# A change to a kernel

A Trainium2 kernel in raw Bass. Each change is traced through the code before it is run; then its result is given, and at the end why.

## The inputs

The reference program's inputs, by name, type and shape:

~~~text
L0_attn_x: float32 [8, 512, 256]
L0_attn_Wq: float32 [256, 256]
L0_attn_bq: float32 [256]
L0_attn_Wk: float32 [256, 256]
L0_attn_bk: float32 [256]
L0_attn_Wv: float32 [256, 256]
L0_attn_bv: float32 [256]
L0_ffn_gate_w: float32 [8, 256]
L0_ffn_gate_b: float32 [8]
L0_ffn_rms_w: float32 [8]
L0_ffn_w1: float32 [8, 256, 512]
L0_ffn_b1: float32 [8, 512]
L0_ffn_w2: float32 [8, 512, 256]
L0_ffn_b2: float32 [8, 256]
L1_attn_Wq: float32 [256, 16, 64]
L1_attn_Wkv_down: float32 [256, 64]
L1_attn_Wk_up: float32 [64, 16, 64]
L1_attn_Wv_up: float32 [64, 16, 64]
L1_attn_Wout: float32 [16, 64, 256]
L1_ffn_attention_mask: float32 [4, 1, 1024, 1024]
L1_ffn_position_ids: int32 [4, 1024]
L1_ffn_router_w: float32 [256, 1]
L1_ffn_router_b: float32 [1]
L1_ffn_wq: float32 [256, 256]
L1_ffn_wk: float32 [256, 256]
L1_ffn_wv: float32 [256, 256]
L1_ffn_wo: float32 [256, 256]
L1_ffn_w1: float32 [256, 1024]
L1_ffn_w2: float32 [1024, 256]
L1_ffn_ln1: float32 [256]
L1_ffn_ln2: float32 [256]
~~~

## The kernel

This version passes the check below. Parts that the changes do not touch are left out, as marked.

~~~python
from contextlib import ExitStack
import numpy as np
import concourse.bass as bass
from concourse import mybir
F32 = mybir.dt.float32
F16 = mybir.dt.float16
I32 = mybir.dt.int32
U32 = mybir.dt.uint32
ALU = mybir.AluOpType
ACT = mybir.ActivationFunctionType
AX = mybir.AxisListType
P = 128
BATCH, SEQ, D = 8, 512, 256
TILES = SEQ // P
# ... lines 15 to 21 left out
WS = 16.0
RSQRT_STEPS = 11
LN_COLUMN_STEPS = 7 + RSQRT_STEPS
HEAD_STEPS = 106
NORM_CONSTANTS = (0.5, 0.25, 1.0 / D, LN_EPS, -0.5, 1.5)
VARIANCE_STEPS, NEWTON_STEPS = 10, 12
NORM_STEPS = TILES + VARIANCE_STEPS + 2 + NEWTON_STEPS + TILES
LN_STEPS = TILES + LN_COLUMN_STEPS + 1
GATE_STEPS = 5 + RSQRT_STEPS + 8
STAGES = 2 * BATCH
# ... lines 32 to 48 left out
def layernorm_stats(dve, step, x4, stats):
    for t in range(TILES):
        dve.bn_stats(stats[:, t, :], x4[:, t, :]).then_inc(step, 1)
def layernorm_variance(dve, step, at, stats, col, var):
    twice_mean, gap, squares, mean = (col[:, i, :] for i in range(4))
    dve.wait_ge(step, at)
    dve.tensor_tensor(twice_mean, stats[:, :, 1], stats[:, :, 4], ALU.add).then_inc(step, 1)
    dve.tensor_tensor(gap, stats[:, :, 1], stats[:, :, 4], ALU.subtract).then_inc(step, 1)
    dve.tensor_tensor(squares, stats[:, :, 2], stats[:, :, 5], ALU.add).then_inc(step, 1)
# ... lines 58 to 62 left out
    dve.scalar_tensor_tensor(var, gap, 0.25, squares, ALU.mult, ALU.add).then_inc(step, 1)
def layernorm_columns(dve, step, at, stats, col, var, rstd, tmp):
    layernorm_variance(dve, step, at, stats, col, var)
    rsqrt_newton(dve, step, at + 7, var, rstd, tmp)
def layernorm_apply(dve, step, at, x4, y4, col, rstd):
    mean = col[:, 3, :]
    dve.wait_ge(step, at)
    for t in range(TILES):
        dve.tensor_scalar(y4[:, t, :], x4[:, t, :], mean[:, t:t + 1], rstd[:, t:t + 1],
                          ALU.subtract, ALU.mult).then_inc(step, 1)
def pool_variance(pool, step, at, stats, col, const, var, minus_half):
# ... lines 74 to 76 left out
    pool.tensor_tensor(twice_mean, stats[:, :, 1], stats[:, :, 4], ALU.add).then_inc(step, 1)
    pool.tensor_tensor(gap, stats[:, :, 1], stats[:, :, 4], ALU.subtract).then_inc(step, 1)
    pool.tensor_tensor(squares, stats[:, :, 2], stats[:, :, 5], ALU.add).then_inc(step, 1)
# ... lines 80 to 87 left out
    pool.tensor_tensor(var, gap, squares, ALU.add).then_inc(step, 1)
    pool.wait_ge(step, at + 9)
    pool.tensor_tensor(minus_half, var, minus, ALU.mult).then_inc(step, 1)
# ... lines 91 to 105 left out
def split_matmul(pe, out, w_hi, w_lo, v_hi, v_lo, first, final):
    pe.matmul(out, w_hi, v_hi, start=first, stop=False)
# ... lines 108 to 110 left out
LATENT = 64
MLA_HEADS, MLA_DIM = 16, 64
MLA_PAIRS = MLA_HEADS // 2
BLOCKED = -1.0e30
M_SCALE, INV_SCALE = 64.0, 256.0
GROUP_HEADS = 4
LEAD = 8
RING = LEAD
# ... lines 119 to 124 left out
PV_BANK = (7, 2)
class LatentSources:
    def __init__(self, nc, stack, program, io):
        def sb(name, shape, dt=F32):
            return stack.enter_context(nc.sbuf_tensor(f"latent_{name}", shape, dt, side="right"))
        def sem(name):
            return program.enter_context(nc.semaphore(f"latent_{name}"))
# ... lines 132 to 134 left out
        self.wout = self.stage[:, KD:2 * KD, :].rearrange("p a n -> p (a n)").rearrange("p (m d) -> p m d", m=MLA_PAIRS)
        kv = sb("kv", [P, MLA_HEADS * MLA_DIM])
        self.wk, self.wv = kv[0:LATENT, :], kv[LATENT:P, :]
        self.down = sb("down", [P, KD, LATENT])
# ... lines 139 to 147 left out
class RouterEarly:
    BATCHES = BATCH - 1
    COLS = BATCHES * TILES
    STATS_AT, COLUMNS_AT = COLS, COLS + LN_COLUMN_STEPS + 1
    def __init__(self, nc, stack):
# ... lines 153 to 156 left out
        self.stats = sb("stats", [P, BATCH * TILES, 6])
        self.ln_col = sb("ln_col", [P, 4, BATCH * TILES])
        self.var = sb("var", [P, BATCH * TILES])
        self.rstd = sb("rstd", [P, BATCH * TILES])
        self.newton = sb("newton", [P, BATCH * TILES])
# ... lines 162 to 165 left out
    def batch_stats(self, dve, step, x, b):
        for t in range(TILES):
            dve.bn_stats(self.stats[:, TILES * b + t, :], x[:, b, t, :]).then_inc(step, 1)
    def columns(self, dve, step, at, lo, hi):
        layernorm_columns(dve, step, at, self.stats[:, lo:hi, :], self.ln_col[:, :, lo:hi], self.var[:, lo:hi],
                          self.rstd[:, lo:hi], self.newton[:, lo:hi])
        dve.wait_ge(step, at + LN_COLUMN_STEPS)
        dve.scalar_tensor_tensor(self.shift[:, lo:hi], self.ln_col[:, 3, lo:hi], -1.0, self.rstd[:, lo:hi], ALU.mult,
                                 ALU.mult).then_inc(step, 1)
    def weigh(self, dve, step, at, x, col, scratch, slots):
# ... lines 176 to 178 left out
        dve.scalar_tensor_tensor(scratch[:, col % slots, :], x[:, b, t, :], self.ln_col[:, 3, col:col + 1],
                                 self.router[:, :], ALU.subtract, ALU.mult,
                                 accum_out=self.w_col[:, b, t:t + 1]).then_inc(step, 1)
def expert_and_head_layers(nc, keep, x, ident, early, sources, io):
    with ExitStack() as ctx:
        def sb(name, shape, dt=F32):
            return ctx.enter_context(nc.sbuf_tensor(name, shape, dt))
        def sem(name):
            return keep.enter_context(nc.semaphore(name))
# ... lines 188 to 209 left out
        for e in range(EXPERTS):
            cols = slice(e * EXPERT_HID, (e + 1) * EXPERT_HID)
            chunks.append((io["w1"][e].rearrange("(k p) h -> p k h", p=P), (KD, EXPERT_HID),
                           w1_hi[:, :, cols], w1_lo[:, :, cols]))
            rows = slice(e * EXPERT_HID // P, (e + 1) * EXPERT_HID // P)
# ... lines 215 to 230 left out
        def split_chunk_head(act, c):
            act.wait_ge(slot_in[c % SLOTS], 16 * (c // SLOTS + 1))
            if c == V_CHUNK:
                for k in range(KD):
                    last = act.activation(by_dim(chunks[c][2], k), staged_values(k), ACT.Copy, scale=WS)
                last.then_inc(chunk_head, 1)
                return
            act.activation(chunks[c][2], staged(c), ACT.Copy, scale=WS).then_inc(chunk_head, 1)
        def split_chunk_tail(dve, c):
            dve.wait_ge(chunk_head, c + 1)
            if c == V_CHUNK:
                for k in range(KD):
                    last = dve.scalar_tensor_tensor(by_dim(chunks[c][3], k), staged_values(k), WS,
                                                    by_dim(chunks[c][2], k), ALU.mult, ALU.subtract)
                last.then_inc(chunk_tail, 1)
                return
            dve.scalar_tensor_tensor(chunks[c][3], staged(c), WS, chunks[c][2], ALU.mult,
                                     ALU.subtract).then_inc(chunk_tail, 1)
# ... lines 249 to 276 left out
        stats = sb("stats", [P, TILES, 6])
        ln_col = sb("ln_col", [P, 4, TILES])
        var = sb("var", [P, TILES])
        rstd = sb("rstd", [P, TILES])
        newton = sb("newton", [P, TILES])
# ... lines 282 to 299 left out
        norm_step = sem("norm_step")
# ... lines 301 to 374 left out
        def pe_stage(pe, n, freed):
            odd, first, last_stage = n % 2, n == 0, n == STAGES - 1
            def up(ht):
                if ht == 0:
                    pe.wait_ge(y_split, y_split_at(n))
                if first and ht % (EXPERT_HID // P) == 0:
                    pe.wait_ge(chunk_tail, 2 * (ht // (EXPERT_HID // P) + 1))
                if not (first and ht < 4):
                    pe.wait_ge(gelu_done, 2 * (n * HID_TILES + ht - 3))
                cols = slice(ht * P, (ht + 1) * P)
# ... lines 385 to 388 left out
            def down(ht):
                if ht == 0 and not first:
                    pe.wait_ge(acc_out, 2 * n)
                pe.wait_ge(tail_done, n * HID_TILES + ht + 1)
                for k in range(KD):
                    cols = slice(k * P, (k + 1) * P)
# ... lines 395 to 400 left out
            for ht in range(HID_TILES):
# ... lines 402 to 405 left out
                if ht == 0 and not first:
# ... lines 407 to 456 left out
        def copy_acc(act, n):
            act.wait_ge(down_done, n * HID_TILES)
            for k in range(KD):
                act.activation(acc_sb[:, k, :], acc[:, k, :], ACT.Identity, bias=b2_sum[:, k:k + 1],
                               scale=1.0 / WS).then_inc(acc_out, 1)
        def add_stage(dve, n, batch):
            dve.wait_ge(acc_turned, n)
            dve.wait_ge(gate_step, n * GATE_STEPS)
            for t in range(TILES):
                xt = x[:, batch, t, :]
                dve.scalar_tensor_tensor(xt, turn_rows[:, t, :], half_gain[:, t:t + 1], xt,
                                         ALU.mult, ALU.add).then_inc(x_added, 1)
        def gate_logits(act, n):
            act.wait_ge(logit_done, n + 1)
            act.activation(logit_rows[:, :], turn[0:EXPERTS, 0, :], ACT.Identity, bias=gate_bias[:, 0:1],
                           scale=1.0 / WS).then_inc(gate_step, 1)
# ... lines 473 to 488 left out
        def gate_shift(dve, at, r, mx, wide):
# ... lines 490 to 498 left out
            dve.tensor_tensor(logit[:, :, :], logit[:, :, :], mx.unsqueeze(2).to_broadcast(wide),
                              ALU.subtract).then_inc(gate_step, 1)
# ... lines 501 to 511 left out
        def split_turned(dve, hi, lo, turned, count, split, at):
# ... lines 513 to 516 left out
            for k in range(KD):
                dve.tensor_tensor(lo[:, k, :], turn[:, k, :], hi[:, k, :], ALU.subtract).then_inc(split, 1)
        def rows_qkv(dve, j, t):
            at = HEAD_STEPS * j + tile_at(t)
            dve.wait_ge(qkv_done, TILES * j + t + 1)
            dve.scalar_tensor_tensor(qk[:, :], turn[:, 0, :], 1.0 / WS, qkv_bias[:, 0:2 * D],
                                     ALU.mult, ALU.add).then_inc(head_step, 1)
            dve.scalar_tensor_tensor(v_rows[:, t, :].rearrange("p (d j) -> p d j", d=HEAD_DIM),
                                     turn[:, 1, 0:D].rearrange("p (d j) -> p d j", d=HEAD_DIM), 1.0 / WS,
# ... lines 526 to 537 left out
            dve.tensor_tensor(out[:, :, :, 0], r[0], r[1], ALU.subtract).then_inc(head_step, 1)
# ... lines 539 to 551 left out
        def half_rows(i):
            return slice(i * HALF * HEADS, (i + 1) * HALF * HEADS)
        def score_shift(dve, j, i):
# ... lines 555 to 559 left out
            dve.tensor_tensor(score[:, rows, :], score[:, rows, :],
                              s_col[:, 0, rows].unsqueeze(2).to_broadcast([P, HALF * HEADS, HEADS]),
                              ALU.subtract).then_inc(head_step, 1)
# ... lines 563 to 589 left out
        def normalise(dve, q, batch, part):
            at = LN_STEPS * q + TILES
            if part == 0:
                layernorm_stats(dve, norm_step, x[:, batch, :, :], stats)
            else:
                if q > 0:
                    dve.wait_ge(normed, TILES * q)
                layernorm_columns(dve, norm_step, at, stats, ln_col, var[:, :], rstd[:, :], newton[:, :])
                dve.wait_ge(norm_step, LN_STEPS * (q + 1) - 1)
                dve.scalar_tensor_tensor(shift[:, :], ln_col[:, 3, :], -1.0, rstd[:, :], ALU.mult,
                                         ALU.mult).then_inc(norm_step, 1)
        def apply_norm(act, q, batch):
            act.wait_ge(norm_step, LN_STEPS * (q + 1))
            for t in range(TILES):
                act.activation(y[:, t, :], x[:, batch, t, :], ACT.Identity, bias=shift[:, t:t + 1],
                               scale=rstd[:, t:t + 1]).then_inc(normed, 1)
        def pool_stage(pool, n):
            odd, first, last_stage = n % 2, n == 0, n == STAGES - 1
            for ht in range(HID_TILES):
# ... lines 609 to 611 left out
                if not (first and ht < GBUF):
                    pool.wait_ge(down_done, n * HID_TILES + ht - GBUF + 1)
                pool.tensor_tensor(g_lo[:, g, :], g_full[:, g, :], g_hi[:, g, :],
                                   ALU.subtract).then_inc(tail_done, 1)
                for b in range(BATCH):
                    if due == z_slot[b] + 5:
                        pool.wait_ge(z_split, SPLIT_STEPS * b + COPY_STEPS)
                        for k in range(KD):
                            pool.tensor_tensor(z_lo[:, k, :], turn_full[:, k, :], z_hi[:, k, :],
                                               ALU.subtract).then_inc(z_split, 1)
                if ht == NEXT_AT + LAG + 1 and not last_stage:
                    pool.wait_ge(y_split, y_split_at(n) + COPY_STEPS)
                    for k in range(KD):
                        pool.tensor_tensor(y_lo[:, 1 - odd, k, :], turn_full[:, k, :], y_hi[:, 1 - odd, k, :],
                                           ALU.subtract).then_inc(y_split, 1)
# ... lines 627 to 656 left out
        def dve_stage(dve, n):
            odd, first, last_stage = n % 2, n == 0, n == STAGES - 1
            if first:
                split_turned(dve, y_hi[:, 0, :, :], y_lo[:, 0, :, :], y_turned, 1, y_split, 0)
            for ht in range(HID_TILES):
                slot = n * HID_TILES + ht
                for c in chunks_at(ht) if first else ():
                    split_chunk_tail(dve, c)
                if ht == 1 and not first:
# ... lines 666 to 680 left out
                if not last_stage and ht == PREP_AT:
                    if first:
# ... lines 683 to 687 left out
        def act_stage(act, n):
            odd, first, last_stage = n % 2, n == 0, n == STAGES - 1
            if not first:
                copy_acc(act, n)
            for ht in range(HID_TILES):
# ... lines 693 to 695 left out
                if not (first and ht < GBUF):
                    act.wait_ge(down_done, n * HID_TILES + ht - GBUF + 1)
                for out in (g_full, g_hi):
                    act.activation(out[:, g, :], hid[:, ht % 4, :], ACT.Gelu, bias=b1_col[:, ht:ht + 1],
                                   scale=1.0 / WS).then_inc(gelu_done, 1)
                for c in chunks_at(ht) if first else ():
# ... lines 702 to 753 left out
        def small_copies(dve):
# ... lines 755 to 757 left out
            dve.tensor_scalar(gate_t[:, :, :], small[:, 128:128 + KD * EXPERTS].rearrange("p (k e) -> p k e", k=KD),
                              WS, None, ALU.mult).then_inc(small_out, 1)
# ... lines 760 to 762 left out
            dve.tensor_tensor(gate_lo[:, :, :], gate_t[:, :, :], gate_hi[:, :, :], ALU.subtract).then_inc(small_out, 1)
# ... lines 764 to 818 left out
ROWS = 64
# ... lines 820 to 829 left out
class LatentWeights:
    def __init__(self, nc, stack):
        def sb(name, shape, dt=F32):
            return stack.enter_context(nc.sbuf_tensor(f"mla_{name}", shape, dt))
        self.a_hi = sb("a_hi", [P, KD, MLA_HEADS, LATENT], F16)
        self.a_lo = sb("a_lo", [P, KD, MLA_HEADS, LATENT], F16)
        self.b_hi = sb("b_hi", [P, MLA_PAIRS, D], F16)
        self.b_lo = sb("b_lo", [P, MLA_PAIRS, D], F16)
        self.down_hi = sb("down_hi", [P, KD, 2, LATENT], F16)
        self.down_lo = sb("down_lo", [P, KD, 2, LATENT], F16)
# ... lines 840 to 842 left out
        self.spread = sb("spread", [P, MLA_HEADS, LATENT], F16)
        self.norm_const = sb("norm_const", [P, len(NORM_CONSTANTS), TILES])
class LatentFold:
    FIRST_BANK = 3
    def __init__(self, nc, stack, sem, ps, ident, sources, weights):
        def sb(name, shape, dt=F32):
            return stack.enter_context(nc.sbuf_tensor(f"fold_{name}", shape, dt))
        self.ps, self.ident, self.to = ps, ident, weights
# ... lines 851 to 854 left out
        self.wq_t = sb("wq_t", [P, MLA_PAIRS, D])
        self.wk_t = sb("wk_t", [P, MLA_PAIRS, 2, LATENT])
        self.wv_t = sb("wv_t", [P, MLA_PAIRS, 2, LATENT])
        self.spread_f = sb("spread_f", [P, MLA_HEADS, LATENT])
        self.block_f = sb("block_f", [P, 2, P])
        self.a_full = sb("a_full", [P, 2, KD, 2, LATENT])
# ... lines 861 to 869 left out
    def turn(self, pe):
        ps, first = self.ps, self.FIRST_BANK
        for i, (w, there) in enumerate(((self.wk, self.k_in), (self.wv, self.v_in))):
            pe.wait_ge(there, 16)
            for m in range(MLA_PAIRS):
                last = pe.transpose(ps[:, first + i, m * LATENT:(m + 1) * LATENT], w[:, m * P:(m + 1) * P],
                                    self.ident[i * LATENT:(i + 1) * LATENT, i * LATENT:(i + 1) * LATENT])
            last.then_inc(self.turned, 1)
        pe.wait_ge(self.q_in, 16)
        for m in range(MLA_PAIRS):
            if m == 6:
                pe.wait_ge(self.turn_out, 2)
            bank = first + (2, 3, 4, 0)[m // 2]
            for k in range(KD):
                at = (m % 2) * D + k * P
                last = pe.transpose(ps[:, bank, at:at + P], self.wq[:, k, m * P:(m + 1) * P], self.ident[:, :])
            if m % 2 == 1:
                last.then_inc(self.turned, 1)
    def bank(self, m):
        return self.FIRST_BANK + m % 4
    def fold(self, pe, m):
# ... lines 891 to 895 left out
        bank = self.bank(m)
        for k in range(KD):
            pe.matmul(self.ps[:, bank, k * P:(k + 1) * P], self.wq_t[:, m, k * P:(k + 1) * P],
                      self.wk_t[:, m, :, :].rearrange("p i c -> p (i c)"), start=True, stop=True)
        pe.matmul(self.ps[:, bank, D:2 * D], self.wv_t[:, m, :, :].rearrange("p i c -> p (i c)"), self.wout[:, m, :],
                  start=True, stop=True).then_inc(self.folded, 1)
    def turned_copies(self, act):
        act.wait_ge(self.cleared, 2)
        for n, w in enumerate((self.wk_t, self.wv_t)):
            act.wait_ge(self.turned, n + 1)
            for i in range(2):
                rows = slice(i * MLA_DIM, (i + 1) * MLA_DIM)
                act.activation(w[rows, :, i, :], self.ps[rows, self.FIRST_BANK + n, :].rearrange("p (m c) -> p m c", c=LATENT),
# ... lines 909 to 913 left out
    def folded_copies(self, act, m):
# ... lines 915 to 917 left out
        act.activation(self.b_full[:, m % 2, :], self.ps[:, self.bank(m), D:2 * D], ACT.Copy, scale=WS)
        act.activation(self.a_full[:, m % 2, :, :, :].rearrange("p k i c -> p (k i c)"), self.ps[:, self.bank(m), 0:D],
                       ACT.Copy, scale=WS).then_inc(self.fold_out, 1)
# ... lines 921 to 923 left out
    def constants(self, pool):
# ... lines 925 to 929 left out
        for n, base in enumerate((0, -32)):
            pool.wait_ge(made, 2 + n)
            pool.affine_select(out=self.spread_f[:, :, :], in_=self.spread_f[:, :, :], compare_op=ALU.not_equal,
                               fill=1.0 / INV_SCALE, base=base, pattern=[[-1, MLA_HEADS], [0, LATENT]],
# ... lines 934 to 944 left out
        pool.tensor_scalar(self.down[:, :, :], self.down[:, :, :], WS, None, ALU.mult).then_inc(self.down_step, 1)
# ... lines 946 to 949 left out
        for i in range(2):
            pool.tensor_tensor(to.down_lo[:, :, i, :], self.down[:, :, :], to.down_hi[:, :, i, :], ALU.subtract)
    def split(self, pool, m):
        to, slot = self.to, m % 2
# ... lines 954 to 956 left out
        pool.tensor_copy(to.b_hi[:, m, :], self.b_full[:, slot, :]).then_inc(self.split_step, 1)
        pool.wait_ge(self.split_step, 4 * m + 2)
        pool.tensor_tensor(a_lo, self.a_full[:, slot, :, :, :], a_hi, ALU.subtract).then_inc(self.split_step, 1)
        pool.tensor_tensor(to.b_lo[:, m, :], self.b_full[:, slot, :], to.b_hi[:, m, :],
                           ALU.subtract).then_inc(self.split_step, 1)
def routed_layer(nc, keep, tag, x, ident, early, io, out=None, sources=None, latent=None):
    with ExitStack() as ctx:
        def sb(name, shape, dt=F32):
            return ctx.enter_context(nc.sbuf_tensor(f"{tag}_{name}", shape, dt))
        def sem(name):
            return keep.enter_context(nc.semaphore(f"{tag}_{name}"))
        ps = ctx.enter_context(nc.psum_tensor(f"{tag}_ps", [P, 8, 512], F32))
# ... lines 969 to 983 left out
        with ExitStack() as part:
# ... lines 985 to 995 left out
            rstd, shift = early.rstd, early.shift
            weights_in = sem("weights_in")
            made = tsem("made")
            norm_step = tsem("norm_step")
# ... lines 1000 to 1008 left out
            COLUMNS_AT = TILES + LN_COLUMN_STEPS + 1
# ... lines 1010 to 1012 left out
            with nc.Block() as block:
# ... lines 1014 to 1024 left out
                def _(pool):
# ... lines 1026 to 1036 left out
                    if fold is not None:
                        fold.constants(pool)
                        for m in range(MLA_PAIRS):
                            fold.split(pool, m)
                @block.vector
                def _(dve):
                    early.batch_stats(dve, norm_step, x, early.BATCHES)
                    early.columns(dve, norm_step, TILES, early.COLS, ALL_TILES)
                    dve.wait_ge(norm_step, COLUMNS_AT)
# ... lines 1046 to 1049 left out
                    dve.tensor_tensor(flat_w, flat_w, rstd[:, :], ALU.mult).then_inc(weigh_step, 1)
# ... lines 1051 to 1097 left out
                def _(pe):
# ... lines 1099 to 1107 left out
                    if fold is not None:
                        for m in range(FOLDS_FIRST, MLA_PAIRS):
# ... lines 1110 to 1118 left out
                def _(act):
                    if fold is not None:
                        fold.turned_copies(act)
                    for b in range(BATCH):
                        if b == early.BATCHES:
                            act.wait_ge(norm_step, COLUMNS_AT)
                        if fold is not None:
                            fold.folded_copies(act, b)
                        for t in range(TILES):
                            col = TILES * b + t
                            act.activation(y[:, b, t, 0:D], x[:, b, t, :], ACT.Identity, bias=shift[:, col:col + 1],
                                           scale=rstd[:, col:col + 1])
# ... lines 1131 to 1169 left out
        zeroed = sem("zeroed")
# ... lines 1171 to 1215 left out
        def angles(dve):
# ... lines 1217 to 1223 left out
            for i, quarter in enumerate((0.0, 0.25)):
# ... lines 1225 to 1229 left out
                dve.tensor_scalar(k, k, ROUND, None, ALU.subtract).then_inc(ang_step, 1)
# ... lines 1231 to 1252 left out
        def half_cols(a):
            return slice(a * HALF_COLS, (a + 1) * HALF_COLS)
# ... lines 1255 to 1305 left out
        def scores(pe, pr):
# ... lines 1307 to 1311 left out
            for m in range(BLOCKS):
                for i in range(2):
                    toks = slice(i * ROWS, (i + 1) * ROWS)
                    for c in range(4):
                        rows = slice(32 * c, 32 * c + HEAD_DIM)
                        last = pe.matmul(ps[toks, S_BANK + c, m * ROWS:(m + 1) * ROWS],
                                         qk_t[rows, pr, m, toks], qk_t[rows, pr, BLOCKS + m, toks],
# ... lines 1319 to 1376 left out
        def put(pe, b):
# ... lines 1378 to 1381 left out
            rows = slice(i * ROWS, (i + 1) * ROWS)
# ... lines 1383 to 1387 left out
        def rotate(dve, pr):
# ... lines 1389 to 1402 left out
            for a in range(2):
                own = slice(a * HEADS, (a + 1) * HEADS)
                parts = [r[m][:, own, :].rearrange("p (c m) i -> p c m i", c=4) for m in range(4)]
                out = qk[:, pr % 2, a, :, :, :].rearrange("p m c d -> p c m d")
                dve.tensor_tensor(out[:, :, :, 0:half], parts[0], parts[1], ALU.subtract).then_inc(rot_step, 1)
# ... lines 1408 to 1412 left out
        def mask_own(dve, pr):
            dve.wait_ge(mask_picked, pr + 1)
            for i in range(2):
                own = slice(i * ROWS, (i + 1) * ROWS)
                dve.tensor_copy(mask_sel[own, pr, :], ps[own, 2, own]).then_inc(mask_done, 1)
        def softmax_shift(dve, pr):
# ... lines 1419 to 1432 left out
            dve.tensor_tensor(sv, sv, mx.unsqueeze(2).to_broadcast([P, HEADS, ROWS]), ALU.subtract).then_inc(s_step, 1)
# ... lines 1434 to 1448 left out
        with nc.Block() as block:
            @block.gpsimd
            def _(pool):
                pool.memset(v_blk[:, :, :, :, :], 0.0).then_inc(zeroed, 1)
                pool.memset(qk[:, :, :, :, :, :], 0.0).then_inc(zeroed, 1)
# ... lines 1454 to 1513 left out
            def _(dve):
# ... lines 1515 to 1530 left out
                dve.wait_ge(zeroed, 2)
# ... lines 1532 to 1545 left out
                def pass_by(b):
                    for t in range(TILES):
                        xt = x[:, b, t, :]
                        dve.scalar_tensor_tensor(xt, y[:, b, t, 0:D], stay[:, t, b:b + 1], xt,
                                                 ALU.mult, ALU.add).then_inc(passed, 1)
                def processed(pr):
# ... lines 1552 to 1560 left out
                    dve.tensor_tensor(proc_lo[:, pr, :], proc[:, pr, :], proc_hi[:, pr, :],
                                      ALU.subtract).then_inc(proc_step, 1)
# ... lines 1563 to 1601 left out
            def _(act):
# ... lines 1603 to 1650 left out
                act.wait_ge(zeroed, 1)
# ... lines 1652 to 1663 left out
def latent_attention_layer(nc, keep, x, ident, early, latent):
    with ExitStack() as ctx:
        def sb(name, shape, dt=F32):
            return ctx.enter_context(nc.sbuf_tensor(f"mla_{name}", shape, dt))
        def sem(name):
            return keep.enter_context(nc.semaphore(f"mla_{name}"))
        ps = ctx.enter_context(nc.psum_tensor("mla_ps", [P, 8, 512], F32))
        a_hi, a_lo, b_hi, b_lo = latent.a_hi, latent.a_lo, latent.b_hi, latent.b_lo
# ... lines 1672 to 1674 left out
        val_hi = sb("val_hi", [P, 2, TILES, P], F16)
        val_lo = sb("val_lo", [P, 2, TILES, P], F16)
        key_top = sb("key_top", [P, 2, SEQ], F16)
        q_lo = sb("q_lo", [P, RING, SEQ], F16)
        inv_hl = sb("inv_hl", [P, SEQ], F16)
# ... lines 1680 to 1682 left out
        stats = sb("stats", [P, TILES, 6])
        ln_col = sb("ln_col", [P, 4, TILES])
        var = sb("var", [P, TILES])
        minus_half = sb("minus_half", [P, TILES])
        rstd = sb("rstd", [P, TILES])
        newton = sb("newton", [P, TILES])
# ... lines 1689 to 1696 left out
        p_lo = sb("p_lo", [P, 2, KEY_COLS], F16)
        o = sb("o", [P, 2, MLA_PAIRS, SEQ])
        o_hi = sb("o_hi", [P, MLA_PAIRS, SEQ], F16)
        o_lo = sb("o_lo", [P, MLA_PAIRS, SEQ], F16)
        weighed = sb("weighed", [P, 4, D])
        sum_row = sb("sum_row", [1, SUM_SLOTS, SEQ])
        sums = sb("sums", [P, 2, SEQ // SUM_ROWS])
        inv = sb("inv", [P, SEQ // SUM_ROWS])
# ... lines 1705 to 1710 stand in the diff
        lat_step = sem("lat_step")
        lat_turned = sem("lat_turned")
        val_out = sem("val_out")
        q_done = sem("q_done")
        q_head = sem("q_head")
        q_twin = [[sem(f"q_twin{i}{j}") for j in range(2)] for i in range(2)]
        q_copied = sem("q_copied")
        q_tail = sem("q_tail")
        s_done = sem("s_done")
        s_rest = sem("s_rest")
        s_max = sem("s_max")
# ... lines 1722 to 1725 left out
        exp_done = sem("exp_done")
        p_tail = sem("p_tail")
        pv_done = sem("pv_done")
        pv_out = sem("pv_out")
# ... lines 1730 to 1732 left out
        spread_done = sem("spread_done")
        scaled = sem("scaled")
        o_head = sem("o_head")
        o_tail = sem("o_tail")
        out_done = sem("out_done")
        x_added = sem("x_added")
        early_step = sem("early_step")
        H = MLA_HEADS
# ... lines 1741 to 1746 stand in the diff
            return (b + h // H, h % H, b * H + h)
        def group_of(b, h):
            if (h + LEAD - 3) % GROUP_HEADS != GROUP_HEADS - 1:
                return None
            last_b, last_h, _ = head_of(b, h + LEAD - 3)
            return (last_b, last_h // GROUP_HEADS) if exists(last_b) else None
        GROUPS = H // GROUP_HEADS
        def stream(engine, step):
            for b in (-1, 0):
                for h in range(H):
                    step(engine, b, b % 2, h)
            with engine.Fori(0, (BATCH - 2) // 2) as two:
                for i in range(2):
                    for h in range(H):
                        step(engine, 2 * two + (1 + i), (1 + i) % 2, h)
            for b in (BATCH - 1, BATCH):
                for h in range(H):
# ... lines 1764 to 1766 left out
            out = flat[:, QUERY_AT[t]:QUERY_AT[t] + (t + 1) * P]
            pe.matmul(out, q_hi[:, h % RING, t * P:(t + 1) * P], key_hl[:, slot, 0:(t + 1) * P], start=True, stop=False)
            return pe.matmul(out[:, t * P:(t + 1) * P], ident_b[:, :], block_q[:, :], start=False, stop=True)
        def queries_read(pe, b, h):
            n = b * H + h + LEAD + h % 2
            if not isinstance(n, int):
                pe.wait_ge(q_copied, n)
            elif n > 0:
# ... lines 1775 to 1784 stand in the diff
                toks = slice(t * P, (t + 1) * P)
                for m in range(MLA_PAIRS):
                    pe.matmul(ps[:, other_bank, 0:D], o_hi[:, m, toks], b_hi[:, m, :], start=(m == 0), stop=False)
                    pe.matmul(ps[:, other_bank, 0:D], o_hi[:, m, toks], b_lo[:, m, :], start=False, stop=False)
                    last = pe.matmul(ps[:, other_bank, 0:D], o_lo[:, m, toks], b_hi[:, m, :], start=False,
                                     stop=(m == MLA_PAIRS - 1))
                last.then_inc(out_done, 1)
            if exists(before) and SPREAD_AT <= h < SPREAD_AT + MLA_PAIRS:
                m = h - SPREAD_AT
                if exists(b):
                    pe.wait_ge(pv_out, 2 * n)
                pe.wait_ge(inv_put, 32 * b)
                if m > 1:
# ... lines 1798 to 1803 stand in the diff
            hb, hh, hn = head_of(b, h + 1)
            if exists(hb):
                if not isinstance(hn, int) or hn > 0:
                    pe.wait_ge(exp_done, 2 * hn)
                if hh % GROUP_HEADS == 0:
                    g = hh // GROUP_HEADS
                    pe.wait_ge(q_tail, hn + GROUP_HEADS)
                    pe.wait_ge(m_put[g % 2], 16 * (hb * (GROUPS // 2) + g // 2 + 1))
                for t in range(TILES):
                    at = 3 * 512 + KEY_AT[t]
                    cols, toks = SEQ - t * P, slice(t * P, (t + 1) * P)
                    pe.matmul(flat[:, at:at + cols], key_hl[:, (slot + (h + 1) // H) % 2, toks],
                              q_hi[:, hh % RING, t * P:], start=True, stop=False)
                    pe.matmul(flat[:, at:at + cols], key_top[:, (slot + (h + 1) // H) % 2, toks],
                              q_lo[:, hh % RING, t * P:], start=False, stop=False)
# ... lines 1819 to 1823 left out
            if group is not None:
                gb, g = group
                pe.wait_ge(s_max, TILES * (gb * H + (g + 1) * GROUP_HEADS))
# ... lines 1827 to 1830 left out
            if exists(after) and h in (*TURN_AT, LATENT_AT, VALUE_AT):
                queries_read(pe, b, h)
            if exists(after) and h in TURN_AT:
                k = TURN_AT.index(h)
                if k == 0:
                    pe.wait_ge(norm_step, NORM_STEPS * (after + 1))
                else:
                    pe.wait_ge(y_split, 2 * KD * after + 2 * k)
# ... lines 1839 to 1841 left out
            if exists(after) and h == LATENT_AT:
                pe.wait_ge(y_split, 2 * KD * (after + 1))
# ... lines 1844 to 1848 left out
            if exists(after) and h == VALUE_AT:
                pe.wait_ge(lat_step, 4 * after + 1)
# ... lines 1851 to 1853 left out
            if exists(b):
# ... lines 1855 to 1857 left out
                if not isinstance(n, int) or n > 1:
                    pe.wait_ge(pv_out, 2 * (n - 1))
                if exists(before) and SPREAD_AT < h <= SPREAD_AT + MLA_PAIRS:
                    pe.wait_ge(scaled, MLA_PAIRS * before + h - SPREAD_AT)
                if exists(before) and OUTPUT_AT < h <= OUTPUT_AT + TILES:
                    pe.wait_ge(x_added, TILES * before + h - OUTPUT_AT)
                for t in range(TILES):
                    out = ps[:, own_bank, t * P:]
                    cols = slice(KEY_AT[t], KEY_AT[t] + SEQ - t * P)
                    hi, lo = p_hi[:, h % 2, cols], p_lo[:, h % 2, cols]
                    pe.matmul(out, val_hi[:, slot, t, :], hi, start=(t == 0), stop=False)
                    pe.matmul(out, val_hi[:, slot, t, :], lo, start=False, stop=False)
                    last = pe.matmul(out, val_lo[:, slot, t, :], hi, start=False, stop=(t == TILES - 1))
                last.then_inc(pv_done, 1)
            hb, hh, hn = head_of(b, h + LEAD - 2)
            if exists(hb):
                pe.wait_ge(s_max, TILES * hn + 1)
                query_scores(pe, (slot + (h + LEAD - 2) // H) % 2, hh, QUERY_TILES[-1]).then_inc(s_rest, 1)
# ... lines 1876 to 1878 left out
            qslot = (slot + (h + LEAD) // H) % 2
            if exists(hb) and h % 2 == 0:
                if not isinstance(hn, int) or hn > 0:
# ... lines 1882 to 1884 left out
                if exists(after) and h == TURN_AT[0] + 1:
                    pe.wait_ge(y_split, 2 * KD * after + 2)
                if exists(after) and h == LATENT_AT:
                    pe.wait_ge(lat_step, 4 * after + 1)
                if exists(after) and h == VALUE_AT + 1:
                    pe.wait_ge(val_out, 2 * (after + 1))
# ... lines 1891 to 1898 left out
            if exists(hb):
                pe.wait_ge(q_twin[hh % 2][hh // 2 % 2], 16 * (hb * (H // 4) + hh // 4 + 1))
                if not isinstance(hn, int) or hn > 0:
                    pe.wait_ge(s_max, TILES * hn)
                if hh == 0:
                    pe.wait_ge(lat_step, 4 * (hb + 1))
                for t in QUERY_TILES[:-1]:
                    last = query_scores(pe, (slot + (h + LEAD - 1) // H) % 2, hh, t)
                last.then_inc(s_done, 1)
        def query_maxima(dve, h, t):
# ... lines 1909 to 1923 stand in the diff
        def early_piece(dve, at):
            last = early.BATCHES - 1
            if at == EARLY_AT:
                dve.wait_ge(x_added, TILES * last)
            if EARLY_AT <= at < EARLY_AT + last:
                early.batch_stats(dve, early_step, x, at - EARLY_AT)
            elif at == EARLY_LAST_AT:
                dve.wait_ge(x_added, TILES * early.BATCHES)
                early.batch_stats(dve, early_step, x, last)
# ... lines 1933 to 1937 left out
        def finish_values(dve, b, slot, h):
            before, other_bank = b - 1, PV_BANK[(h + 1) % 2]
            if exists(before) and SPREAD_AT <= h < SPREAD_AT + MLA_PAIRS:
                m = h - SPREAD_AT
                dve.wait_ge(spread_done, MLA_PAIRS * before + m + 1)
                dve.tensor_tensor(o[:, 1 - slot, m, :], o[:, 1 - slot, m, :], ps[:, other_bank, :],
                                  ALU.mult).then_inc(scaled, 1)
            if exists(before) and OUTPUT_AT <= h < OUTPUT_AT + TILES:
# ... lines 1946 to 1952 stand in the diff
            other_bank = PV_BANK[(h + 1) % 2]
            hb, hh, hn = head_of(b, h + LEAD - 2)
            if exists(hb):
                dve.wait_ge(s_done, hn + 1)
                for t in QUERY_TILES[:-1]:
                    query_maxima(dve, hh, t)
            if h % 2 == 0:
                finish_values(dve, b, slot, h)
            group = group_of(b, h)
            if group is not None:
                gb, g = group
# ... lines 1964 to 1976 stand in the diff
                    dve.wait_ge(sum_put[i], 16 * (H // SUM_SLOTS) * b)
                dve.reciprocal(inv[:, :], sums[:, 1 - slot, :]).then_inc(inv_step, 1)
                dve.wait_ge(inv_step, 3 * before + 1)
                dve.tensor_scalar(inv_part[:, 0, :], inv[:, :], INV_SCALE, None, ALU.mult).then_inc(inv_step, 1)
                dve.wait_ge(inv_step, 3 * before + 2)
                dve.scalar_tensor_tensor(inv_part[:, 1, :], inv[:, :], INV_SCALE, inv_part[:, 0, :],
                                         ALU.mult, ALU.subtract).then_inc(inv_step, 1)
            if exists(after) and h in TURN_AT:
                k = TURN_AT.index(h)
                dve.wait_ge(y_split, 2 * (KD * after + k) + 1)
                dve.tensor_tensor(y_lo[:, 1 - slot, k, :], ps[:, 6, :], y_hi[:, 1 - slot, k, :],
                                  ALU.subtract).then_inc(y_split, 1)
            if exists(after) and h == LATENT_AT:
                dve.wait_ge(lat_done, after + 1)
                dve.tensor_scalar(lat[:, :], ps[:, 6, :], 1.0 / WS, None, ALU.mult).then_inc(lat_step, 1)
                dve.wait_ge(lat_step, 4 * after + 1)
                dve.tensor_copy(key_hl[:, 1 - slot, :], lat[:, :]).then_inc(lat_step, 1)
                dve.tensor_copy(key_top[0:LATENT, 1 - slot, :], lat[0:LATENT, :]).then_inc(lat_step, 1)
                dve.wait_ge(lat_step, 4 * after + 2)
                tails = slice(LATENT, P)
                dve.tensor_tensor(key_hl[tails, 1 - slot, :], lat[tails, :], key_hl[tails, 1 - slot, :],
                                  ALU.subtract).then_inc(lat_step, 1)
            if exists(after) and h == VALUE_AT:
                dve.wait_ge(lat_turned, after + 1)
                src = ps[:, 6, :].rearrange("p (t c) -> p t c", t=TILES)[:, :, 0:LATENT]
                dve.tensor_copy(val_hi[:, 1 - slot, :, 0:LATENT], src).then_inc(val_out, 1)
                dve.wait_ge(val_out, 2 * after + 1)
                dve.tensor_tensor(val_lo[:, 1 - slot, :, 0:LATENT], src, val_hi[:, 1 - slot, :, 0:LATENT],
                                  ALU.subtract).then_inc(val_out, 1)
# ... lines 2006 to 2012 left out
            if exists(hb):
                dve.wait_ge(exp_done, 2 * (hn + 1))
                dve.tensor_tensor(p_lo[:, hh % 2, :], p_full[:, hh % 2, :], p_hi[:, hh % 2, :],
                                  ALU.subtract).then_inc(p_tail, 1)
            if isinstance(b, int) and b >= BATCH - 1:
                early_piece(dve, (b - BATCH + 1) * H + h)
        def scalar_step(act, b, slot, h):
            before, after, n, own_bank = b - 1, b + 1, b * H + h, PV_BANK[h % 2]
            hb, hh, hn = head_of(b, h + 1)
            if exists(hb):
                act.wait_ge(st_done, hn + 1)
                for out in (p_full, p_hi):
                    act.activation(out[:, hh % 2, :], flat[:, 3 * 512:3 * 512 + KEY_COLS], ACT.Exp,
                                   scale=float(MLA_DIM) ** -0.5).then_inc(exp_done, 1)
            if exists(after) and h in TURN_AT:
                k = TURN_AT.index(h)
                act.wait_ge(y_turned, KD * after + k + 1)
                act.activation(y_hi[:, 1 - slot, k, :], ps[:, 6, :], ACT.Copy).then_inc(y_split, 1)
            if h % 2 == 0 and exists(before) and SPREAD_AT <= h < SPREAD_AT + MLA_PAIRS:
                m = h - SPREAD_AT
                act.wait_ge(scaled, MLA_PAIRS * before + m + 1)
                act.activation(o_hi[:, m, :], o[:, 1 - slot, m, :], ACT.Copy).then_inc(o_head, 1)
            if exists(b):
                i = h % SUM_SLOTS
                if not isinstance(b, int) or b > 0 or h >= SUM_SLOTS:
                    act.wait_ge(sum_put[i], 16 * (b * (H // SUM_SLOTS) + h // SUM_SLOTS))
                act.wait_ge(pv_done, n + 1)
                rows = slice((h % 2) * LATENT, (h % 2 + 1) * LATENT)
                act.activation(sum_row[:, i, :], ps[LATENT:LATENT + 1, own_bank, :], ACT.Copy).then_inc(pv_out, 1)
                act.activation(o[rows, slot, h // 2, :], ps[0:LATENT, own_bank, :], ACT.Copy).then_inc(pv_out, 1)
            if h % 2 == 1 and exists(before) and SPREAD_AT <= h < SPREAD_AT + MLA_PAIRS:
                m = h - SPREAD_AT
                act.wait_ge(scaled, MLA_PAIRS * before + m + 1)
                act.activation(o_hi[:, m, :], o[:, 1 - slot, m, :], ACT.Copy).then_inc(o_head, 1)
            hb, hh, hn = head_of(b, h + LEAD)
            if exists(hb) and h % 2 == 0:
                act.wait_ge(q_done, hb * MLA_PAIRS + hh // 2 + 1)
                for i in range(2):
                    own = slice(i * LATENT, (i + 1) * LATENT)
                    act.activation(q_hi[own, (hh + i) % RING, :], ps[own, 6, :], ACT.Copy,
                                   scale=1.0 / WS).then_inc(q_head, 1)
                if not isinstance(hn, int) or hn >= 4:
                    act.wait_ge(q_tail, hn - 2)
# ... lines 2056 to 2065 stand in the diff
                m = h - SPREAD_AT
                pool.wait_ge(o_head, MLA_PAIRS * before + m + 1)
                pool.tensor_tensor(o_lo[:, m, :], o[:, 1 - slot, m, :], o_hi[:, m, :], ALU.subtract).then_inc(o_tail, 1)
            hb, hh, hn = head_of(b, h + LEAD)
            if exists(hb) and h % 2 == 0:
                pool.wait_ge(q_copied, hn + 2)
                for i in range(2):
                    ring, own = (hh + i) % RING, slice(i * LATENT, (i + 1) * LATENT)
                    if i == 1:
                        pool.wait_ge(q_tail, hn + 1)
                        if exists(before) and SPREAD_AT <= h < SPREAD_AT + MLA_PAIRS:
                            pool.wait_ge(o_tail, MLA_PAIRS * before + h - SPREAD_AT + 1)
                    pool.tensor_tensor(q_lo[0:LATENT, ring, :], q_full[own, hh // 2 % 2, :], q_hi[own, ring, :],
                                       ALU.subtract).then_inc(q_tail, 1)
                pool.wait_ge(q_tail, hn + 2)
        def dma_step(sp, b, slot, h):
            group = group_of(b, h)
            if group is not None:
# ... lines 2084 to 2086 left out
                sp.dma_start(q_lo[LATENT:LATENT + 1, at:at + GROUP_HEADS, :], m_neg[:, g % 2, :]).then_inc(m_put[g % 2], 16)
            if exists(b):
                i = h % SUM_SLOTS
                sp.wait_ge(pv_out, 2 * (b * H + h) + 2)
                sp.dma_start(sums[h * SUM_ROWS:(h + 1) * SUM_ROWS, slot, :], sum_row[:, i, :]).then_inc(sum_put[i], 16)
            hb, hh, hn = head_of(b, h + LEAD)
            if exists(hb) and h % 2 == 0:
                for i in range(2):
                    ring = (hh + i) % RING
                    own, twin = (slice(j * LATENT, (j + 1) * LATENT) for j in (i, 1 - i))
                    sp.wait_ge(q_head, hn + i + 1)
                    sp.dma_start(q_hi[twin, ring, :], q_hi[own, ring, :]).then_inc(q_twin[i][hh // 2 % 2], 16)
            if exists(b - 1) and h == INVERT_AT:
                sp.wait_ge(inv_step, 3 * b)
                for i in range(2):
                    sp.dma_start(inv_hl[32 * i:32 * i + H, :], inv_part[:, i, :]).then_inc(inv_put, 16)
# ... lines 2103 to 2109 stand in the diff
                stream(dve, vector_step)
            @block.scalar
            def _(act):
                stream(act, scalar_step)
            @block.gpsimd
            def _(pool):
# ... lines 2116 to 2122 stand in the diff
        self.stack, self.program, self.semaphores = stack, program, []
    def enter_context(self, semaphore):
        self.semaphores.append(self.stack.enter_context(semaphore))
        return self.semaphores[-1]
    def software(self, semaphore):
        return self.program.enter_context(semaphore)
def macaron_kernel(nc, io, out):
    with ExitStack() as ctx:
        x = ctx.enter_context(nc.sbuf_tensor("x", [P, BATCH, TILES, D], F32))
# ... lines 2132 to 2189 left out
~~~

## The check

Each version is built for the chip and then run in the instruction-level simulator with its race detector on. The run must end, and the outputs must be finite and agree with the reference within bounds. A version can fail by a data race, a semaphore race, a deadlock, NaN or inf, wrong values, a read of memory that it has not written, or a refusal by the build. The simulator fills memory that was never written with NaN and refuses most reads of bytes that still belong to an earlier tile.

## Change 1, to the kernel above

~~~diff
--- before.py
+++ after.py
@@ -1705,6 +1705,7 @@
         inv_part = sb("inv_part", [P, 2, SEQ // SUM_ROWS], F16)
         zeroed = sem("zeroed")
         norm_step = sem("norm_step")
+        first_step = sem("first_step")
         y_turned = sem("y_turned")
         y_split = sem("y_split")
         lat_done = sem("lat_done")
@@ -1741,6 +1742,7 @@
         NORM_AT, GUESS_AT, APPLY_AT = 0, 2, 4
         TURN_AT, LATENT_AT, VALUE_AT = (5, 7), 8, 9
         INVERT_AT, SPREAD_AT, OUTPUT_AT = 1, 3, H - TILES - 1
+        LAST_AT, LAST_BANK = SPREAD_AT + 4, (0, 1, 3, 4)
         def exists(b):
             return not isinstance(b, int) or 0 <= b < BATCH
         def head_of(b, h):
@@ -1775,10 +1777,9 @@
                 pe.wait_ge(q_copied, min(n, BATCH * H))
         def finish_head(pe, b, h):
             before, n, other_bank = b - 1, b * H + h, PV_BANK[(h + 1) % 2]
-            if exists(before) and OUTPUT_AT <= h < OUTPUT_AT + TILES:
+            if exists(b) and exists(before) and OUTPUT_AT <= h < OUTPUT_AT + TILES:
                 t = h - OUTPUT_AT
-                if exists(b):
-                    pe.wait_ge(pv_out, 2 * n)
+                pe.wait_ge(pv_out, 2 * n)
                 pe.wait_ge(o_tail, MLA_PAIRS * b)
                 if t > 1:
                     pe.wait_ge(x_added, TILES * before + t - 1)
@@ -1798,6 +1799,20 @@
                     pe.wait_ge(scaled, MLA_PAIRS * before + m - 1)
                 pe.matmul(ps[:, other_bank, :], spread[:, 2 * m:2 * m + 2, :].rearrange("p a c -> p (a c)"), inv_hl[:, :],
                           start=True, stop=True).then_inc(spread_done, 1)
+            if isinstance(b, int) and b == BATCH and LAST_AT <= h < LAST_AT + MLA_PAIRS:
+                last_output(pe, h - LAST_AT)
+        def last_output(pe, m):
+            if m == 0:
+                pe.wait_ge(s_max, TILES * BATCH * H)
+                pe.wait_ge(exp_done, 2 * BATCH * H)
+            pe.wait_ge(o_tail, MLA_PAIRS * (BATCH - 1) + m + 1)
+            for t in range(TILES):
+                toks, out = slice(t * P, (t + 1) * P), ps[:, LAST_BANK[t], 0:D]
+                pe.matmul(out, o_hi[:, m, toks], b_hi[:, m, :], start=(m == 0), stop=False)
+                pe.matmul(out, o_hi[:, m, toks], b_lo[:, m, :], start=False, stop=False)
+                last = pe.matmul(out, o_lo[:, m, toks], b_hi[:, m, :], start=False, stop=(m == MLA_PAIRS - 1))
+                if m == MLA_PAIRS - 1:
+                    last.then_inc(out_done, 1)
         def tensor_step(pe, b, slot, h):
             before, after, n = b - 1, b + 1, b * H + h
             own_bank, other_bank = PV_BANK[h % 2], PV_BANK[(h + 1) % 2]
@@ -1909,15 +1924,25 @@
             j, g = h % GROUP_HEADS, h // GROUP_HEADS
             dve.tensor_reduce(m_col[:, g % 2, t, j:j + 1], flat[:, QUERY_AT[t]:QUERY_AT[t] + (t + 1) * P],
                               AX.X, ALU.max).then_inc(s_max, 1)
-        def set_tiles(dve):
-            dve.memset(key_top[LATENT:P, :, :], 0.0).then_inc(zeroed, 1)
+        def set_tiles(pool):
             for slot in range(2):
-                dve.memset(val_hi[:, slot, :, LATENT:P], 1.0)
-                dve.memset(val_lo[:, slot, :, LATENT:P], 0.0)
-            dve.wait_ge(zeroed, 1)
-            dve.memset(key_top[LATENT:LATENT + 1, :, :], M_SCALE)
-            dve.memset(q_lo[LATENT:P, :, :], 0.0)
-            dve.memset(inv_hl[:, :], 0.0).then_inc(zeroed, 1)
+                pool.memset(val_hi[:, slot, :, LATENT:P], 1.0)
+                pool.memset(val_lo[:, slot, :, LATENT:P], 0.0)
+            pool.memset(inv_hl[:, :], 0.0).then_inc(zeroed, 1)
+            pool.wait_ge(zeroed, 1)
+            pool.memset(key_top[LATENT:P, :, :], 0.0).then_inc(zeroed, 1)
+            pool.wait_ge(zeroed, 2)
+            pool.memset(key_top[LATENT:LATENT + 1, :, :], M_SCALE).then_inc(zeroed, 1)
+            pool.wait_ge(zeroed, 3)
+            pool.memset(q_lo[LATENT:P, :, :], 0.0).then_inc(zeroed, 1)
+            pool.wait_ge(zeroed, 4)
+        def first_norm(dve):
+            layernorm_stats(dve, first_step, x[:, 0, :, :], stats)
+            layernorm_columns(dve, first_step, TILES, stats, ln_col, var[:, :], rstd[:, :], newton[:, :])
+            dve.wait_ge(first_step, TILES + LN_COLUMN_STEPS)
+            for t in range(TILES):
+                dve.tensor_scalar(y[:, t, :], x[:, 0, t, :], ln_col[:, 3, t:t + 1], rstd[:, t:t + 1],
+                                  ALU.subtract, ALU.mult).then_inc(norm_step, NORM_STEPS // TILES)
         EARLY_AT = LEAD + 1
         EARLY_LAST_AT = H
         EARLY_WEIGHTS = {H + SPREAD_AT - 1: (0, 8), H + SPREAD_AT + MLA_PAIRS - 1: (8, early.COLS)}
@@ -1946,7 +1971,8 @@
                 t = h - OUTPUT_AT
                 dve.wait_ge(out_done, TILES * before + t + 1)
                 xt = x[:, before, t, :]
-                dve.scalar_tensor_tensor(xt, ps[:, other_bank, 0:D], 1.0 / WS, xt, ALU.mult,
+                bank = other_bank if exists(b) else LAST_BANK[t]
+                dve.scalar_tensor_tensor(xt, ps[:, bank, 0:D], 1.0 / WS, xt, ALU.mult,
                                          ALU.add).then_inc(x_added, 1)
         def vector_step(dve, b, slot, h):
             before, after = b - 1, b + 1
@@ -1964,13 +1990,14 @@
                 dve.wait_ge(m_turned, gb * GROUPS + g + 1)
                 dve.tensor_scalar(m_neg[:, g % 2, :], ps[0:GROUP_HEADS, 6, :], -1.0 / M_SCALE, None,
                                   ALU.mult).then_inc(m_out, 1)
-            if exists(after) and h == NORM_AT:
+            first = isinstance(b, int) and after == 0
+            if first and h == NORM_AT:
+                first_norm(dve)
+            if exists(after) and not first and h == NORM_AT:
                 layernorm_stats(dve, norm_step, x[:, after, :, :], stats)
-                if isinstance(b, int) and after == 0:
-                    set_tiles(dve)
-            if exists(after) and h == GUESS_AT:
+            if exists(after) and not first and h == GUESS_AT:
                 rsqrt_start(dve, norm_step, NORM_STEPS * after + TILES + VARIANCE_STEPS, var[:, :], rstd[:, :])
-            if exists(after) and h == APPLY_AT:
+            if exists(after) and not first and h == APPLY_AT:
                 layernorm_apply(dve, norm_step, NORM_STEPS * (after + 1) - TILES, x[:, after, :, :], y, ln_col, rstd[:, :])
             if exists(before) and h == INVERT_AT:
                 for i in range(SUM_SLOTS):
@@ -2056,10 +2083,13 @@
                 act.activation(q_full[:, hh // 2 % 2, :], ps[:, 6, :], ACT.Copy, scale=1.0 / WS).then_inc(q_copied, 2)
         def pool_step(pool, b, slot, h):
             before, after = b - 1, b + 1
-            if exists(after) and h == NORM_AT:
+            first = isinstance(b, int) and after == 0
+            if first and h == NORM_AT:
+                set_tiles(pool)
+            if exists(after) and not first and h == NORM_AT:
                 pool_variance(pool, norm_step, NORM_STEPS * after + TILES, stats, ln_col, norm_const,
                               var[:, :], minus_half[:, :])
-            if exists(after) and h == GUESS_AT:
+            if exists(after) and not first and h == GUESS_AT:
                 pool_newton(pool, norm_step, NORM_STEPS * after + TILES + VARIANCE_STEPS + 2, norm_const,
                             minus_half[:, :], rstd[:, :], newton[:, :])
             if exists(before) and SPREAD_AT <= h < SPREAD_AT + MLA_PAIRS:
@@ -2103,7 +2133,7 @@
         with nc.Block() as block:
             @block.tensor
             def _(pe):
-                pe.wait_ge(zeroed, 2)
+                pe.wait_ge(zeroed, 4)
                 stream(pe, tensor_step)
             @block.vector
             def _(dve):
@@ -2116,7 +2146,7 @@
                 stream(pool, pool_step)
             @block.sync
             def _(sp):
-                sp.wait_ge(zeroed, 2)
+                sp.wait_ge(zeroed, 4)
                 stream(sp, dma_step)
 class Kept:
     def __init__(self, stack, program):
~~~

### Trace

1. The hunks in order.
- New semaphore `first_step`.
- New constants `LAST_AT` = 7 and `LAST_BANK` = (0, 1, 3, 4).
- `finish_head`: the output matmuls at h = 11..14 now need `exists(b)`, so b = 8 no longer takes them.
- `last_output`: at b = 8, h = 7..14, pair m goes into banks 0, 1, 3, 4; waits on `s_max`, `exp_done`, `o_tail`; increments `out_done`.
- `set_tiles` moves from Vector to GpSimd, with four `zeroed` steps; PE and SP wait for 4.
- `first_norm`: batch 0's layernorm runs wholly on Vector, using `stats`, `ln_col`, `var`, `rstd`, `newton`, `y`, with `norm_step` raised by `NORM_STEPS // TILES`.
- `finish_values` picks its bank by `exists(b)`.
- `vector_step` and `pool_step` skip the old norm pieces when `first`.

2. The `norm_step` total. NORM_STEPS = 4 + 10 + 2 + 12 + 4 = 32, and 32 // 4 = 8. The four `tensor_scalar` give 8, 16, 24, 32. PE waits `NORM_STEPS * (after + 1)` = 32 for batch 0, which needs all four. At b = 0 the stats of batch 1 raise it to 36, and `pool_variance` has base 32 + 4 = 36. Later bases follow unchanged. Could batch 1's stats increments stand in for a missing tile? They sit behind the tiles on the Vector queue, which the Trainium skill's PSUM page describes as strict FIFO, and tile 3's 8 is needed to pass 24 before they add. An increment above 1 on a compute instruction is also in the passing lines, `then_inc(q_copied, 2)`.

3. Inside `first_norm`. Stats bring `first_step` to 4 and `layernorm_variance` waits `at` = 4. Columns add 7 + 11 = 18 steps, so the final value is 22, and the wait is `TILES + LN_COLUMN_STEPS` = 22. That wait stands between the last write of `rstd` and its use as a pointer scalar, the stale-read case the skill warns of on Vector. Arguments have the same shapes as in `normalise`; the mean is column 3, as in `layernorm_apply`. `tensor_scalar` takes two fp32 pointer scalars, the same form as there. Nothing is read before it is written: `stats`, then `ln_col`, `var`, `rstd`.

4. Does GpSimd in batch 1 overwrite columns Vector still reads? It writes `ln_col`, `var`, `minus_half` at base 36, and 36 comes only after the four applies, the last readers of `ln_col` and `rstd`. `newton` was last used before `first_step` 22. `minus_half` is not needed in batch 0 now and is written by `pool_variance` before `pool_newton` reads it. `rsqrt_start` writes `rstd` from Vector after its wait for `norm_step` 46, a count that comes only after the four applies' increments. Ordered.

5. Loop dispatch. `first` is true only for the Python integer b = -1. Inside `Fori`, b is symbolic and `isinstance` gives False, so the old norm path stays. b = 0 has after = 1 and takes the old path. At b = 7 and 8, `after` does not exist.

6. `set_tiles` on GpSimd. `zeroed` goes 1 (`inv_hl`), 2 (`key_top` zeros), 3 (the M_SCALE row), 4 (`q_lo`). Row 64 of `key_top` is written twice; `pool.wait_ge(zeroed, 2)` lies between, so the two writes are ordered. The `val_hi` and `val_lo` memsets carry no increment. Each Q7 core takes instruction N+1 only after its own share of N, and completion needs all eight cores, so the following `inv_hl` memset at value 1 covers them. All targets are SBUF, legal for GpSimd, and 1.0 and 64.0 are exact in fp16.

7. Who else touches these tiles? Vector writes `key_top[0:LATENT]` and `val_hi[..., 0:LATENT]`: other partitions or other columns than the memsets, so no byte is shared. GpSimd writes `q_lo[0:LATENT]`, disjoint too. SP's DMAs into `q_lo[LATENT]` and `inv_hl` come after `sp.wait_ge(zeroed, 4)`, and PE reads after `pe.wait_ge(zeroed, 4)`. GpSimd issues the memsets first, with no wait on another engine, so neither 4 can be missed.

8. Start of the last output. At b = 8, h = 7, m = 0, PE waits `s_max` = 4 * 128 = 512. Total increments are four per head over 128 heads, the last head's being issued around b = 7, h = 9 by `head_of(b, h + LEAD - 2)`. `exp_done` 256 comes with head 127 at b = 7, h = 14. Both are reached without PE's later work. Query scores lie in what `s_max` releases, and key scores begin at `3 * 512`, released by `exp_done`. Thus banks 0, 1, 3, 4 have no remaining reader whichever layout `QUERY_AT` holds. Other b = 8 uses of PSUM are spreads in `PV_BANK` (7, 2), which is disjoint.

9. Does a cycle form now that `out_done` comes only at h = 14? Vector at h = 11 waits 4 * 7 + 1 = 29. PE must reach m = 7 at h = 14, needing `o_tail` 56 + 8 = 64. GpSimd gives that at h = 10, after `o_head` 64 from ACT, after `scaled` 64 from Vector at h = 10, before Vector's wait at h = 11. The spread for m = 7 waits `scaled` 62, already given. A middle trip: h = 10, m = 3 needs `o_tail` 60, produced from pair 3 scaled at h = 6. PE's `x_added` waits at h = 12..15 sit under `exists(b)` and vanish. Early pieces need `x_added` only up to 28, from b = 7; the left-out lines for `EARLY_WEIGHTS` are not shown in full. No cycle is visible.

10. Operands and flags. `o_tail` m + 1 covers `o_lo[:, m]`, and GpSimd had waited `o_head` m + 1, which covers `o_hi[:, m]`. ACT meanwhile writes larger m, other bytes. Each bank holds one group: start at m = 0 first product, then none until m = 7. A `start` clears bits only in its own bank, and the intervening spread `start=True` hits bank 7 or 2, so partial sums over h = 7..14 stay. The three products equal the old ones, so the sum is the same.

11. The read side. At m = 7 `out_done` goes 29, 30, 31, 32 in t order. Vector reads bank `LAST_BANK[t]` after 28 + t + 1, while PE may write the next bank, a different one: no collision. For b = 1..7, `other_bank` stays and matches `finish_head`. `out_done` entered b = 8 at 28, four for each of seven batches.

12. Growth is one semaphore and no SBUF. The semaphore total cannot be formed from the printed lines; nothing printed points to a limit.

13. Weighing. No printed line leaves a fault. The riskiest access is the `start=True` matmul into score banks 0, 1, 3, 4, closed by `pe.wait_ge(s_max, TILES * BATCH * H)` and `pe.wait_ge(exp_done, 2 * BATCH * H)`. The forecast is that the version passes.

Verdict before the run: it passes the check (chance of passing: 88 in 100).

### Result

The version passed the check.

## Why change 1 passed

A near version failed with a data race:

~~~text
RaceCondition: Serialization hazard (Pool instruction with Q7 core 0 writing SBUF partitions 64-79 then Pool instruction with Q7 core 4 writing SBUF partitions 64-79): the earlier instruction is Pool instruction #650 and engine Pool is only synchronized with Pool instructions through #649 when the current instruction issues; two Q7 cores both reading, or both writing, the same 16 SBUF partitions at the same time can corrupt data and hang the Pool engine (seen on trn2 hardware). Make the Pool engine wait for the earlier instruction's completion before it issues the current one.
Earlier instruction:
[cut]
~~~

From that version to this one:

~~~diff
--- before.py
+++ after.py
@@ -1926,12 +1926,15 @@
                               AX.X, ALU.max).then_inc(s_max, 1)
         def set_tiles(pool):
-            pool.memset(key_top[LATENT:P, :, :], 0.0).then_inc(zeroed, 1)
             for slot in range(2):
                 pool.memset(val_hi[:, slot, :, LATENT:P], 1.0)
                 pool.memset(val_lo[:, slot, :, LATENT:P], 0.0)
+            pool.memset(inv_hl[:, :], 0.0).then_inc(zeroed, 1)
             pool.wait_ge(zeroed, 1)
-            pool.memset(key_top[LATENT:LATENT + 1, :, :], M_SCALE)
-            pool.memset(q_lo[LATENT:P, :, :], 0.0)
-            pool.memset(inv_hl[:, :], 0.0).then_inc(zeroed, 1)
+            pool.memset(key_top[LATENT:P, :, :], 0.0).then_inc(zeroed, 1)
+            pool.wait_ge(zeroed, 2)
+            pool.memset(key_top[LATENT:LATENT + 1, :, :], M_SCALE).then_inc(zeroed, 1)
+            pool.wait_ge(zeroed, 3)
+            pool.memset(q_lo[LATENT:P, :, :], 0.0).then_inc(zeroed, 1)
+            pool.wait_ge(zeroed, 4)
         def first_norm(dve):
             layernorm_stats(dve, first_step, x[:, 0, :, :], stats)
@@ -2131,5 +2134,5 @@
             @block.tensor
             def _(pe):
-                pe.wait_ge(zeroed, 2)
+                pe.wait_ge(zeroed, 4)
                 stream(pe, tensor_step)
             @block.vector
@@ -2144,5 +2147,5 @@
             @block.sync
             def _(sp):
-                sp.wait_ge(zeroed, 2)
+                sp.wait_ge(zeroed, 4)
                 stream(sp, dma_step)
 class Kept:
~~~

The change could most easily have broken in `set_tiles`, once its memsets moved from Vector to GpSimd. The rule comes from the message: two Q7 cores must not both write the same 16 partitions at once, and cores count from the operand's start. `key_top[LATENT:P, :, :]` starts at 64, so core 0 writes 64-79. `val_hi[:, slot, :, LATENT:P]` starts at 0, so core 4 writes 64-79. The bytes are disjoint, yet the pair conflicts.

The near version issued the `key_top` memset and then the `val_hi` memset with no wait between. That is likely the reported pair, since the message does not name the tensors. Its `q_lo` memset followed directly by `inv_hl` has the same form.

Here the start-0 memsets (`val_hi`, `val_lo`, `inv_hl`) come first. `pool.wait_ge(zeroed, 1)` separates them from the start-64 ones. After the last start-64 memset, `pool.wait_ge(zeroed, 4)` holds the next Pool instruction. Whether the waits for 2 and 3 could go is not run. In the passing kernel these memsets stood on `dve`, where no Q7 cores divide the partitions.

PE and SP wait for 4, so their reads and DMAs follow every memset.

On a chip. No chip run of this version is shown, and a pass in the simulator leaves that open.

The trace in hindsight. The forecast was right, but its reasons miss the main risk. Steps 6 and 7 come nearest: step 6 credits the waits for ordering the twice-written row 64, and step 7 tests shared bytes ("no byte is shared"). Neither counts cores from the start partition, so the change from start 0 to start 64 goes unseen. Step 13 names the score banks as riskiest instead.

Recounted: 32 // 4 = 8, 4 + 18 = 22, 4 * 128 = 512, 4 * 7 + 1 = 29, 56 + 8 = 64. Step 8 rested partly on the left-out `QUERY_AT`, step 9 on left-out early-weight lines, step 12 on an unprinted semaphore total. The pass settles those doubts for the check only.

To carry over. When memsets move to GpSimd, work out for each neighbouring pair which Q7 core, counted from the operand's start partition, touches each 16-partition group, and look for a Pool completion wait wherever the start changes, even if the bytes are disjoint.
